# Three attention phases and two mixture-of-experts blocks over 1024 tokens

A Trainium2 kernel in raw Bass, and a series of changes to it. Each change is traced through the code, then its result is given.

Each attention phase works through 16 units of four heads. PE writes raw scores for the row maxima into PSUM banks 0 to 3, shifted scores into banks 4 and 5, value sums into bank 6 and their transposes into bank 7. DVE reduces the maxima and SP copies them into row `ROW_MAX` of `Qop`, where row `ROW_MAX` of `Kop` subtracts them inside the score matmul; ACT then applies the exponential and copies bank 6 out, and DVE divides by the softmax sum. In `step` u, PE interleaves the max slots of unit u + 2, the scores of unit u, the values of unit u - 1 and the transposes of unit u - 2, while Pool stages `Vcur` and, under a full mask, `mcur`. Counting semaphores such as `max_ps`, `max_done`, `o_ready` and `norm_done` are all that orders the engines.

## The inputs

The reference program's inputs, by name, type and shape:

~~~text
x: float32 [4, 256, 128]
ctx_1024: float32 [4, 512, 128]
mask_BxS2_bk0: bool [4, 512]
mask_BxSxS2_bk1: bool [4, 256, 512]
L0_xattn_Wq: float32 [128, 128]
L0_xattn_bq: float32 [128]
L0_xattn_Wkv: float32 [256, 128]
L0_xattn_bkv: float32 [256]
L0_xattn_qn_w: float32 [8]
L0_xattn_qn_b: float32 [8]
L0_xattn_kn_w: float32 [8]
L0_xattn_kn_b: float32 [8]
L0_xattn_Wo: float32 [128, 128]
L0_xattn_bo: float32 [128]
L0_ffn_Wq: float32 [128, 128]
L0_ffn_bq: float32 [128]
L0_ffn_Wk: float32 [128, 128]
L0_ffn_bk: float32 [128]
L0_ffn_Wv: float32 [128, 128]
L0_ffn_bv: float32 [128]
L0_ffn_Wo: float32 [128, 128]
L0_ffn_bo: float32 [128]
L0_ffn_gW: float32 [128, 8]
L0_ffn_gb: float32 [8]
L0_ffn_W1: float32 [8, 128, 256]
L0_ffn_b1: float32 [8, 256]
L0_ffn_W2: float32 [8, 256, 128]
L0_ffn_b2: float32 [8, 128]
L0_ffn_ln1_g: float32 [128]
L0_ffn_ln1_b: float32 [128]
L0_ffn_ln2_g: float32 [128]
L0_ffn_ln2_b: float32 [128]
L1_xattn_Wq: float32 [128, 16, 8]
L1_xattn_bq: float32 [16, 8]
L1_xattn_Wk: float32 [128, 16, 8]
L1_xattn_bk: float32 [16, 8]
L1_xattn_Wv: float32 [128, 16, 8]
L1_xattn_bv: float32 [16, 8]
L1_xattn_Wo: float32 [16, 8, 128]
L1_xattn_bo: float32 [128]
L1_ffn_w_router: float32 [128, 8]
L1_ffn_b_router: float32 [8]
L1_ffn_w1: float32 [8, 128, 512]
L1_ffn_b1: float32 [8, 512]
L1_ffn_w2: float32 [8, 512, 128]
L1_ffn_b2: float32 [8, 128]
~~~

## The kernel

This version passes the check below. Parts that the changes do not touch are left out, as marked.

~~~python
import concourse.bass as bass
from concourse import mybir
from contextlib import ExitStack
F32 = mybir.dt.float32
BF16 = mybir.dt.bfloat16
U8 = mybir.dt.uint8
U32 = mybir.dt.uint32
ALU = mybir.AluOpType
ACT = mybir.ActivationFunctionType
AX = mybir.AxisListType
P = 128
B, SQ, SK, D = 4, 256, 512, 128
H, DH = 16, 8
TOK = B * SQ
NT = TOK // P
HU = 4
UPB = H // HU
UNITS = B * UPB
QT = SQ // P
E = 8
CH = 512
QPART = (0, 0, 0, 1, 1, 2)
KPART = (0, 1, 2, 0, 1, 0)
K_RUNS = ((0, 3), (3, 2), (5, 1))
ROW_MASK, ROW_MAX = 64, 96
KROWS = ROW_MAX + 1
VW = 32
MASKED = -(2.0 ** 99)
LOWEST = -3.0e38
ONES_PAIR = 1.0019378662109375
MINUS_ONES_PAIR = -1.0058441162109375
ISQ = DH ** -0.5
class Phase:
    def __init__(self, name, nk, sem, qk_norm, mask):
        self.name, self.nk, self.qk_norm, self.mask = name, nk, qk_norm, mask
        self.kw = nk * P
        kc = B * self.kw // CH
        jobs = []
        for c in range(kc):
            jobs.append(("k", c))
            if c < TOK // CH:
                jobs.append(("q", c))
        self.jobs = jobs
        self.vt = B * nk
        s = lambda what: sem(f"{name}_{what}")
        self.w_loaded = s("w_loaded")
        self.proj_ready = s("proj_ready")
        self.u_ready = qk_norm and s("u_ready")
        self.cent_ready = qk_norm and s("cent_ready")
        self.sq_ready = qk_norm and s("sq_ready")
        self.var_ready = qk_norm and s("var_ready")
        self.sd_ready = qk_norm and s("sd_ready")
        self.full_ready = s("full_ready")
        self.hi_ready = s("hi_ready")
        self.rest_ready = s("rest_ready")
        self.mid_ready = s("mid_ready")
        self.parts_ready = s("parts_ready")
        self.kept = [s(f"kept{r}") for r in range(2)]
        self.placed = s("placed")
        self.maskrow_placed = mask != "full" and s("maskrow_placed")
        self.v_ps = s("v_ps")
        self.v_ready = s("v_ready")
        self.v_masked = mask == "key" and s("v_masked")
        self.vcur_ready = s("vcur_ready")
        self.mcur_ready = mask == "full" and s("mcur_ready")
        self.max_ps = s("max_ps")
        self.max_done = s("max_done")
        self.max_half = mask == "full" and s("max_half")
        self.max_col = mask == "full" and s("max_col")
        self.max_row = s("max_row")
        self.max_placed = [s(f"max_placed{r}") for r in range(2)]
        self.st_ps = s("st_ps")
        self.exp_done = s("exp_done")
        self.pv_done = s("pv_done")
        self.o_ready = s("o_ready")
        self.ot_ps = s("ot_ps")
        self.rd_ready = s("rd_ready")
        self.norm_done = s("norm_done")
        self.att_ps = s("att_ps")
        self.att_ready = s("att_ready")
        self.out_ps = s("out_ps")
        self.out_done = s("out_done")
def batches(a, j):
    kind, c = a.jobs[j]
    w = a.kw if kind == "k" else SQ
    return range(c * CH // w, (c + 1) * CH // w), w
def kept_total(a, j):
    return sum(16 * len(batches(a, i)[0]) for i in range(j % 2, j + 1, 2))
def placed_total(a):
    return sum(16 * len(batches(a, j)[0]) * len(K_RUNS if a.jobs[j][0] == "k" else QPART)
               for j in range(len(a.jobs)))
class NormSemaphores:
    def __init__(self, sem):
        self.var_ready = sem("norm_var_ready")
        self.sd_ready = sem("norm_sd_ready")
        self.done = sem("norm_done")
        self.t_ps = sem("norm_t_ps")
        self.t_ready = sem("norm_t_ready")
class Norm:
    def __init__(self, i, halves_before, tiles_before, shared):
        self.i, self.half0, self.tile0 = i, halves_before, tiles_before
        self.var_ready, self.sd_ready, self.done = shared.var_ready, shared.sd_ready, shared.done
        self.t_ps, self.t_ready = shared.t_ps, shared.t_ready
class GateSemaphores:
    def __init__(self, sem):
        self.logit_ps = sem("gate_logit_ps")
        self.shifted = sem("gate_shifted")
        self.gate_exp = sem("gate_exp")
        self.weight_ready = sem("gate_weight_ready")
        self.wt_ps = sem("gate_wt_ps")
        self.wt_ready = sem("gate_wt_ready")
        self.b2_ps = sem("gate_b2_ps")
        self.acc_ready = sem("gate_acc_ready")
class Moe:
    def __init__(self, i, ft, sem, gates, act, topk):
        self.i, self.ft, self.act, self.topk, self.gates = i, ft, act, topk, gates
        s = lambda what: sem(f"moe{i}_{what}")
        self.small_loaded = s("small_loaded")
        self.w_loaded = [s(f"w_loaded{r}") for r in range(2)]
        self.up_ps = s("up_ps")
        self.hid_ready = s("hid_ready")
        self.down_ps = s("down_ps")
        self.down_done = s("down_done")
def build(nc, I, out):
    ctx = ExitStack()
    with ctx:
        sb = lambda name, shape, dt=F32: ctx.enter_context(nc.sbuf_tensor(name, shape, dt))
        sem = lambda name: ctx.enter_context(nc.semaphore(name))
        PS = ctx.enter_context(nc.psum_tensor("PS", [P, 8, CH], F32))
        Kop = sb("Kop", [P, B * H, SK], BF16)
        Qop = sb("Qop", [P, B * H, SQ], BF16)
        Kself = Kop[:].rearrange("p a (c k) -> p (a c) k", k=SQ)[:, 0:B * H, :]
        scratch = sb("scratch", [P, 16 * CH])
        X = sb("X", [P, NT, D])
        XN = sb("XN", [P, NT, D])
        XB = sb("XB", [P, NT, D])
        xT = sb("xT", [P, TOK])
        ctxT = sb("ctxT", [P, B * SK])
        att = sb("att", [P, B, QT, D])
        parts = sb("parts", [P, 2, 3, CH], BF16)
        Vall = sb("Vall", [P, B * H, 4, DH + 1])
        Vcur = sb("Vcur", [P, 2, 4, HU, VW])
        mqk = sb("mqk", [P, B * QT, SK], BF16)
        mkq = sb("mkq", [P, B * 2, 2 * SQ], BF16)
        osb = sb("osb", [P, 2, SQ])
        mcur = sb("mcur", [P, 2, QT, SK], BF16)
        junk = parts[:].rearrange("p r s c -> p (r s) c")
        mstf = sb("mstf", [P, 2, 32])
        gate = sb("gate", [P, 2, 4])
        mst = sb("mst", [P, 2, 32], BF16)
        mtr = sb("mtr", [P, 2, 32], BF16)
        ident = sb("ident", [P, P])
        identb = sb("identb", [P, P], BF16)
        cmat = sb("cmat", [P, P])
        gmat = sb("gmat", [P, P])
        iota = sb("iota", [P, E])
        keep = sb("keep", [P, B * 4])
        keepraw = sb("keepraw", [P, B * 4], U8)
# ... lines 159 to 163 left out
        eps6 = sb("eps6", [P, 1])
        rden = sb("rden", [P, 2, QT * HU])
        gl = [sb(f"gl{i}", [P, NT, E]) for i in range(4)]
        g8 = sb("g8", [P, NT, 8])
# ... lines 168 to 174 left out
        W = {}
# ... lines 176 to 207 left out
        A = [Phase("ax", 4, sem, True, "key"), Phase("as", 2, sem, False, None),
# ... lines 209 to 212 left out
        N = [Norm(i, 2 * (i - (i > 3)), NT * i + (i > 2), norms) for i in range(6)]
        gate_sems = GateSemaphores(sem)
        M = [Moe(0, 2, sem, gate_sems, ACT.Relu, 2), Moe(1, 4, sem, gate_sems, ACT.Gelu, 1)]
# ... lines 216 to 218 left out
        kept_q = nc.dram_tensor("kept_q", (B, 3 * DH, H, SQ), BF16, kind="Internal").ap()
        kept_k = {nk: nc.dram_tensor(f"kept_k{nk}", (B, 3 * DH, H, nk * P), BF16, kind="Internal").ap()
# ... lines 221 to 223 left out
        def _(sp):
# ... lines 225 to 245 left out
            def place_parts(a):
                def place(j):
                    sp.wait_ge(a.kept[j % 2], kept_total(a, j))
                    k = a.jobs[j][0] == "k"
                    op = (Kop if a.nk == 4 else Kself) if k else Qop
                    back = (kept_k[a.nk] if k else kept_q)
                    for b in batches(a, j)[0]:
                        for first, n in (K_RUNS if k else [(t, 1) for t in range(len(QPART))]):
                            part = (KPART if k else QPART)[first]
                            sp.dma_start(op[first * DH:(first + n) * DH, b * H:(b + 1) * H, :],
                                         back[b, part * DH:(part + n) * DH, :, :]).then_inc(a.placed, 16)
# ... lines 257 to 265 left out
                place(len(a.jobs) - 1)
            def place_max(a, u, par, half):
                sp.wait_ge(a.max_row, u + 1)
                for g in range(4):
                    dst = Qop[ROW_MAX:ROW_MAX + 1, bass.ds(u * HU, HU), :].rearrange(
                        "o h (q g j) -> o (h q) g j", q=QT, g=4)[:, :, g, :]
                    sp.dma_start(dst, mtr[32 * g:32 * g + HU * QT, par, :]).then_inc(a.max_placed[par], 16)
            def attention(a):
                if a.mask == "key":
                    sp.wait_ge(pool_rows, B + 1)
                    for half in range(2):
                        sp.dma_start(Kop[ROW_MAX:ROW_MAX + 1, half * 32:(half + 1) * 32, :].rearrange("o a k -> o (a k)").bitcast(F32),
                                     I["minus_ones"]).then_inc(a.maskrow_placed, 16)
                    sp.wait_ge(maskrow_ready, 1)
                    for h in range(H):
                        sp.dma_start(
                            Kop[ROW_MASK:ROW_MASK + 1, :, :].rearrange("o (b h) k -> o b h k", h=H)[:, :, h, :],
                            maskrow.rearrange("o (b k) -> o b k", b=B)).then_inc(a.maskrow_placed, 16)
                place_parts(a)
                place_max(a, 0, 0, 0)
                place_max(a, 1, 1, 0)
                with sp.Fori(1, UNITS // 2) as k:
                    place_max(a, 2 * k, 0, k)
                    place_max(a, 2 * k + 1, 1, k)
            def experts(i, m):
                def load(e, slot, name):
                    w = m.ft * P
                    sp.dma_start(w1s[:, slot, 0:w + m.ft], I[f"w1{i}"][bass.ds(e, 1), :, :].rearrange("e p f -> p (e f)")).then_inc(m.w_loaded[slot], 16)
                    sp.dma_start(w2s[:, slot, 0:w], I[f"w2{i}"][bass.ds(e, 1), :, :].rearrange("e p f -> p (e f)")).then_inc(m.w_loaded[slot], 16)
                load(0, 0, "")
                load(1, 1, "")
                with sp.Fori(1, E // 2) as k:
                    sp.wait_ge(m.down_ps, (2 * k - 1) * NT)
                    load(2 * k, 0, "")
                    sp.wait_ge(m.down_ps, 2 * k * NT)
                    load(2 * k + 1, 1, "")
            attention(A[0])
            sp.wait_ge(A[0].pv_done, UNITS)
            sp.dma_start(mkq_raw, I["mask1_kq"]).then_inc(masks_loaded, 16)
            sp.wait_ge(zerorow_ready, 1)
# ... lines 306 to 309 left out
            attention(A[1])
            sp.wait_ge(A[1].pv_done, UNITS)
            experts(0, M[0])
            sp.wait_ge(M[0].down_ps, E * NT)
            attention(A[2])
            sp.wait_ge(A[2].pv_done, UNITS)
            experts(1, M[1])
            sp.wait_ge(M[1].down_done, E * NT)
# ... lines 318 to 320 left out
        def _(pool):
            for b in range(B):
                nc.gpsimd.memset(Kop[:, b * H:(b + 1) * H, :].bitcast(F32), 0.0).then_inc(pool_rows, 1)
            nc.gpsimd.memset(Qop[:].bitcast(F32), ONES_PAIR).then_inc(pool_rows, 1)
            nc.gpsimd.memset(Vcur[:], 0.0)
            nc.gpsimd.memset(mst[:], 0.0)
# ... lines 327 to 330 left out
            nc.gpsimd.memset(Vall[:], 1.0).then_inc(pool_const, 1)
            pool.wait_ge(masks_loaded, 16 * 3)
            nc.gpsimd.tensor_scalar(mqk[:], mraw, MASKED, None,
                                    ALU.mult).then_inc(mqk_ready, 1)
            def stage(a, u, par, first=False):
                if not first:
                    pool.wait_ge(a.pv_done, u - 1)
                src = Vall[:, bass.ds(u * HU, HU), 0:a.nk, :].rearrange("p h k d -> p k h d")
                last = nc.gpsimd.tensor_copy(Vcur[:, par, 0:a.nk, :, 0:DH + 1], src)
                last.then_inc(a.vcur_ready, 1)
            def stage_mask(a, u, par, first=False):
                if a.mask == "full":
                    if not first:
                        pool.wait_ge(a.max_row, u - 1)
                    nc.gpsimd.tensor_copy(mcur[:, par, :, :], mqk[:, bass.ds(u // UPB * QT, QT), :]).then_inc(a.mcur_ready, 1)
            for a in A:
                if a.mask == "key":
                    pool.wait_ge(a.v_ready, a.vt)
                    pool.wait_ge(dve_const, 1)
                    for t in range(a.vt):
                        b, k = divmod(t, a.nk)
                        v = Vall[:, b * H:(b + 1) * H, k, :]
                        nc.gpsimd.tensor_scalar(v, v, keep[:, t:t + 1], None, ALU.mult).then_inc(a.v_masked, 1)
                    pool.wait_ge(a.v_masked, a.vt)
                else:
                    pool.wait_ge(a.v_ready, a.vt)
                stage_mask(a, 0, 0, True)
                stage_mask(a, 1, 1, True)
                stage(a, 0, 0, True)
                stage(a, 1, 1, True)
                stage_mask(a, 2, 0)
                stage_mask(a, 3, 1)
                with pool.Fori(1, UNITS // 2 - 1) as k:
                    stage(a, 2 * k, 0)
                    stage_mask(a, 2 * k + 2, 0)
                    stage(a, 2 * k + 1, 1)
                    stage_mask(a, 2 * k + 3, 1)
                stage(a, UNITS - 2, 0)
                stage(a, UNITS - 1, 1)
                if a.mask == "key":
                    pool.wait_ge(a.vcur_ready, UNITS)
                    nc.gpsimd.memset(Vall[:], 1.0).then_inc(pool_const, 1)
        @block.scalar
        def _(act):
            def norm_sd(n):
                act.wait_ge(n.var_ready, n.i + 1)
                nc.scalar.activation(sd[:], veps[:], ACT.Sqrt).then_inc(n.sd_ready, 1)
            def norm_transposed(n):
                for half in range(2):
                    act.wait_ge(n.t_ps, n.half0 + half + 1)
                    nc.scalar.copy(xT[:, half * CH:(half + 1) * CH], PS[:, 6 + half, :]).then_inc(n.t_ready, 1)
            def prepare(a):
                nj = len(a.jobs)
                if a.qk_norm:
                    act.wait_ge(pool_const, 1)
                    for j in range(nj):
                        act.wait_ge(a.cent_ready, j + 1)
                        nc.scalar.copy(cbuf[:, j, :], PS[:, j, :])
                        nc.scalar.activation(ubuf[:, j, :], PS[:, j, :], ACT.Square).then_inc(a.sq_ready, 1)
                    for j in range(nj):
                        act.wait_ge(a.var_ready, j + 1)
                        nc.scalar.activation(ubuf[:, j, :], PS[:, j, :], ACT.Sqrt, bias=eps6[:]).then_inc(a.sd_ready, 1)
                for j in range(nj):
                    r = j % 2
                    act.wait_ge(a.full_ready, j + 1)
                    if j >= 2:
                        act.wait_ge(a.kept[r], kept_total(a, j - 2))
                    nc.scalar.copy(parts[:, r, 0, :], ubuf[:, j, :]).then_inc(a.hi_ready, 1)
                    act.wait_ge(a.rest_ready, j + 1)
                    nc.scalar.copy(parts[:, r, 1, :], rbuf[:, r, :]).then_inc(a.mid_ready, 1)
            def exps(a, u, par, first=False):
                if not first:
                    act.wait_ge(a.pv_done, u - 1)
                for s in range(2 * a.nk):
                    act.wait_ge(a.st_ps, u * 2 * a.nk + s + 1)
                    nc.scalar.activation(prob[:, par, s * CH:(s + 1) * CH], PS[:, 4 + s % 2, :],
                                         ACT.Exp).then_inc(a.exp_done, 1)
            def evacuate(a, u, par, first=False):
                act.wait_ge(a.pv_done, u + 1)
                if not first:
                    act.wait_ge(a.ot_ps, u - 1)
                nc.scalar.copy(osb[:, par, :], PS[:, 6, 0:SQ]).then_inc(a.o_ready, 1)
            def attention(i, a):
                exps(a, 0, 0, True)
                exps(a, 1, 1, True)
                evacuate(a, 0, 0, True)
                exps(a, 2, 0)
                evacuate(a, 1, 1, True)
                with act.Fori(1, UNITS // 2 - 1) as k:
                    exps(a, 2 * k + 1, 1)
                    evacuate(a, 2 * k, 0)
                    exps(a, 2 * k + 2, 0)
                    evacuate(a, 2 * k + 1, 1)
                exps(a, UNITS - 1, 1)
                evacuate(a, UNITS - 2, 0)
                evacuate(a, UNITS - 1, 1)
                for half in range(2):
                    act.wait_ge(a.att_ps, half + 1)
                    nc.scalar.mul(xT[:, half * CH:(half + 1) * CH], PS[:, half, :],
                                  ISQ if i == 2 else 1.0).then_inc(a.att_ready, 1)
            def gates(m):
                act.wait_ge(m.gates.shifted, m.i + 1)
                nc.scalar.activation(gl[1][:], gl[0][:], ACT.Exp).then_inc(m.gates.gate_exp, 1)
                act.wait_ge(m.gates.wt_ps, m.i + 1)
                nc.scalar.copy(wT[:].rearrange("e (a c) -> e a c", a=2), PS[0:E, 1:3, :]).then_inc(m.gates.wt_ready, 1)
            def experts(i, m):
                def hidden(e, j, n0):
                    c = j % 2
                    if n0 is not None:
                        act.wait_ge(m.down_ps, n0)
                    for f in range(m.ft):
                        act.wait_ge(m.up_ps, (e * 2 + c) * m.ft + f + 1)
                        bank = (j * m.ft + f) % 4
                        nc.scalar.activation(hid[:, c, f, :], PS[:, bank, :], m.act,
                                             bias=w1s[:, j // 2, m.ft * P + f:m.ft * P + f + 1]).then_inc(m.hid_ready, 1)
# ... lines 446 to 449 left out
                with act.Fori(1, E // 2) as k:
                    for j in range(4):
                        hidden(2 * k + j // 2, j, k * 16 + 4 * (j - 1))
            act.wait_ge(const_loaded, 16 * 8)
            nc.scalar.copy(identb[:], ident[:]).then_inc(identb_ready, 1)
            norm_sd(N[0])
            norm_transposed(N[0])
# ... lines 457 to 476 left out
        def _(dve):
            steps = [0]
            def link(ins):
                steps[0] += 1
                ins.then_inc(dve_step, 1)
                dve.wait_ge(dve_step, steps[0])
            def count(ins):
                steps[0] += 1
                ins.then_inc(dve_step, 1)
            def sync():
                dve.wait_ge(dve_step, steps[0])
            V = nc.vector
            def over_tiles(t):
                return t[:].unsqueeze(1).to_broadcast([P, NT, D])
# ... lines 491 to 526 left out
            def split(a, j):
                r = j % 2
                dve.wait_ge(a.hi_ready, j + 1)
                V.tensor_tensor(rbuf[:, r, :], ubuf[:, j, :], parts[:, r, 0, :],
                                ALU.subtract).then_inc(a.rest_ready, 1)
                dve.wait_ge(a.mid_ready, j + 1)
                V.tensor_tensor(parts[:, r, 2, :], rbuf[:, r, :], parts[:, r, 1, :],
                                ALU.subtract).then_inc(a.parts_ready, 1)
            def values(i, a):
                if i == 0:
                    dve.wait_ge(pool_const, 1)
                if i == 1:
                    dve.wait_ge(pool_const, 2)
                for t in range(a.vt):
                    b, k = divmod(t, a.nk)
                    if t % 4 == 0:
                        dve.wait_ge(a.v_ps, t // 4 + 1)
                    V.tensor_tensor(Vall[:, b * H:(b + 1) * H, k, 0:DH],
                                    PS[:, 6 + t // 4 % 2, t % 4 * D:(t % 4 + 1) * D].rearrange("p (h d) -> p h d", d=DH),
                                    W[f"bv{i}"][:].rearrange("p (h d) -> p h d", d=DH), ALU.add).then_inc(a.v_ready, 1)
            def maxima(a, u, par, first=False):
                if not first:
                    dve.wait_ge(a.max_row, u - 1)
                if a.mask == "full":
                    dve.wait_ge(a.mcur_ready, u + 1)
                    dve.wait_ge(mqk_ready, 1)
                    for s in range(2 * a.nk):
                        if s % 2 == 0:
                            dve.wait_ge(a.max_ps, u * 2 * a.nk + s + 2)
                            V.memset(gate[:, par, s // 2:s // 2 + 1], 0.0)
                        V.tensor_tensor_reduce(out=junk[:, s % 4, :], in0=PS[:, s % 4, :], in1=mcur[:, par, s % 2, :],
                                               scale=1.0, scalar=LOWEST, op0=ALU.add, op1=ALU.max,
                                               accum_out=mstf[:, par, s:s + 1]).then_inc(
                                                   a.max_done if s % 2 else a.max_half, 1)
                    dve.wait_ge(a.max_done, (u + 1) * a.nk)
                    V.tensor_copy(mst[:, par, 0:2 * a.nk], mstf[:, par, 0:2 * a.nk]).then_inc(a.max_col, 1)
                    dve.wait_ge(a.max_col, u + 1)
                else:
                    for p in range(a.nk):
                        dve.wait_ge(a.max_ps, u * 2 * a.nk + 2 * p + 2)
                        banks = PS[:, p % 2 * 2:p % 2 * 2 + 2, :]
                        if a.nk == 4:
                            V.tensor_reduce(mst[:, par, 2 * p:2 * p + 2], banks, AX.X, ALU.max).then_inc(a.max_done, 1)
                        else:
                            V.tensor_reduce(mst[:, par, 4 * p:4 * p + 4].rearrange("p (i q) -> p q i", q=2),
                                            banks.rearrange("p q (i k) -> p q i k", i=2), AX.X,
                                            ALU.max).then_inc(a.max_done, 1)
                    dve.wait_ge(a.max_done, (u + 1) * a.nk)
                if not first:
                    dve.wait_ge(a.max_placed[par], (u - par) * 32)
                V.transpose(mtr[:, par, :], mst[:, par, :]).then_inc(a.max_row, 1)
            def normalise(a, u, par, first=False):
                dve.wait_ge(a.ot_ps, u + 1)
                o = PS[:, 7, :].rearrange("p (r q h c) -> p r q h c", r=2, q=QT, h=HU)[:, 0]
                rd = rden[:, par, :].rearrange("p (q h) -> p q h", q=QT)
                V.reciprocal(rd, o[:, :, :, DH]).then_inc(a.rd_ready, 1)
                dve.wait_ge(a.rd_ready, u + 1)
                dst = att[:, bass.ds(u // UPB, 1), :, bass.ds(u % UPB * HU * DH, HU * DH)].rearrange(
                    "p b q (h d) -> p (b q) h d", h=HU)
                V.tensor_tensor(dst, o[:, :, :, 0:DH],
                                rd.unsqueeze(3).to_broadcast([P, QT, HU, DH]), ALU.mult).then_inc(a.norm_done, 1)
            def attention(i, a):
                maxima(a, 0, 0, True)
                maxima(a, 1, 1, True)
                maxima(a, 2, 0)
                maxima(a, 3, 1)
                maxima(a, 4, 0)
                if i == 0:
                    dve.wait_ge(mqk_ready, 1)
                normalise(a, 0, 0)
                with dve.Fori(1, UNITS // 2 - 2) as k:
                    maxima(a, 2 * k + 3, 1)
                    normalise(a, 2 * k - 1, 1)
                    maxima(a, 2 * k + 4, 0)
                    normalise(a, 2 * k, 0)
                maxima(a, UNITS - 1, 1)
                for u in range(UNITS - 5, UNITS):
                    normalise(a, u, u % 2)
            def project_out(i, a, res, dst):
                for t in range(NT):
                    dve.wait_ge(a.out_ps, t // 4 + 1)
                    V.tensor_tensor(dst[:, t, :], PS[:, 2 + t // 4, t % 4 * D:(t % 4 + 1) * D], res[:, t, :],
                                    ALU.add).then_inc(a.out_done, 1)
                dve.wait_ge(a.out_done, NT)
            def gates(i, m, res):
                g0, g1, g2, g3 = (g[:] for g in gl)
# ... lines 613 to 644 left out
            def experts(i, m):
                def add(e, first=False):
                    for t in range(NT):
                        n = e * NT + t
                        dve.wait_ge(m.down_ps, n + 1)
                        if not first:
                            dve.wait_ge(m.down_done, n + 1 - NT)
                        V.scalar_tensor_tensor(XB[:, t, :], PS[:, 4 + t % 4, 0:D],
                                               gw_[:, t, bass.ds(e, 1)], XB[:, t, :],
                                               ALU.mult, ALU.add).then_inc(m.down_done, 1)
# ... lines 655 to 702 left out
        def _(pe):
            mm = nc.tensor.matmul
            def norm_transpose(n, extra=0):
                pe.wait_ge(const_loaded, 16 * 8)
                for half in range(2):
                    pe.wait_ge(n.done, n.tile0 + 4 * half + 4)
                    if extra:
                        pe.wait_ge(n.done, n.tile0 + NT + extra)
                    for t in range(4 * half, 4 * half + 4):
                        last = nc.tensor.transpose(PS[:, 6 + half, t % 4 * P:(t % 4 + 1) * P], XN[:, t, :], ident[:])
                    last.then_inc(n.t_ps, 1)
            def prepare(i, a, n):
                pe.wait_ge(a.w_loaded, 16 * 8)
                pe.wait_ge(ctx_loaded, 16)
                for j, (kind, c) in enumerate(a.jobs):
                    src = xT if kind == "q" else a.src
                    if j == 0 or src is xT:
                        pe.wait_ge(n.t_ready, n.half0 + 2)
                    mm(PS[:, j, :], W[f"{kind}{i}"][:], src[:, c * CH:(c + 1) * CH], start=True, stop=True).then_inc(a.proj_ready, 1)
                if a.qk_norm:
                    for j in range(len(a.jobs)):
                        pe.wait_ge(a.u_ready, j + 1)
                        mm(PS[:, j, :], cmat[:], ubuf[:, j, :], start=True, stop=True).then_inc(a.cent_ready, 1)
                    for j in range(len(a.jobs)):
                        pe.wait_ge(a.sq_ready, j + 1)
                        mm(PS[:, j, :], gmat[:], ubuf[:, j, :], start=True, stop=True).then_inc(a.var_ready, 1)
                for t in range(a.vt):
                    if t % 4 == 0 and t >= 8:
                        pe.wait_ge(a.v_ready, t - 4)
                    last = mm(PS[:, 6 + t // 4 % 2, t % 4 * D:(t % 4 + 1) * D], a.src[:, t * P:(t + 1) * P],
                              W[f"v{i}"][:], start=True, stop=True)
                    if t % 4 == 3:
                        last.then_inc(a.v_ps, 1)
            def max_slot(a, u, s, first=False):
                n = u * 2 * a.nk + s
                if s % 2 == 0 and not (first and s < 4):
                    pe.wait_ge(a.max_done, u * a.nk + s // 2 - 1)
                bank = s % 4
                hp, q = divmod(s, 2)
                if a.nk == 4:
                    last = mm(PS[:, bank, :], unit_head(Qop, u, hp, ROW_MAX, q * P, P),
                              unit_head(Kop, u, hp, ROW_MAX, 0, SK), start=True, stop=True)
                else:
                    for i in range(2):
                        last = mm(PS[:, bank, i * SQ:(i + 1) * SQ], unit_head(Qop, u, 2 * hp + i, ROW_MAX, q * P, P),
                                  unit_head(Kself, u, 2 * hp + i, ROW_MAX, 0, SQ), start=True, stop=True)
                last.then_inc(a.max_ps, 1)
            def unit_head(op, u, h, rows, first, n):
                return op[0:rows, bass.ds(u * HU + h, 1), first:first + n].rearrange("p o c -> p (o c)")
            def score_slot(a, u, s, first=False):
                n = u * 2 * a.nk + s
                if not (first and s < 2):
                    pe.wait_ge(a.exp_done, n - 1)
                bank = 4 + s % 2
                h, kt0 = divmod(2 * s, a.nk)
                K = Kop if a.nk == 4 else Kself
                if a.mask == "full":
                    mm(PS[:, bank, :], identb[:], mkq[:, bass.ds(u // UPB * 2 + s % 2, 1), :].rearrange("p o k -> p (o k)"),
                       start=True, stop=False, skip_group_check=True)
                for kk in range(2):
                    last = mm(PS[:, bank, kk * SQ:(kk + 1) * SQ],
                              unit_head(K, u, h, KROWS, (kt0 + kk) * P, P), unit_head(Qop, u, h, KROWS, 0, SQ),
                              start=a.mask != "full", stop=True, skip_group_check=True)
                last.then_inc(a.st_ps, 1)
            def value_tile(a, u, par, kt):
                for h in range(HU):
                    last = mm(PS[32 * h:32 * h + 32, 6, 0:SQ], Vcur[:, par, kt, h, :],
                              prob[:, par, (h * a.nk + kt) * SQ:(h * a.nk + kt + 1) * SQ],
                              start=kt == 0, stop=kt == a.nk - 1)
                if kt == a.nk - 1:
                    last.then_inc(a.pv_done, 1)
            def to_tokens(a, u, par, first=False):
                pe.wait_ge(a.o_ready, u + 1)
                if not first:
                    pe.wait_ge(a.norm_done, u)
                for q in range(QT):
                    last = nc.tensor.transpose(PS[:, 7, q * P:(q + 1) * P], osb[:, par, q * P:(q + 1) * P], ident[:])
                last.then_inc(a.ot_ps, 1)
            def step(a, u, par, half, maxes=True, scores=True, values=True, tokens=True, first=False, ftok=False):
                if scores:
                    pe.wait_ge(a.max_placed[par], half * 64 + 64)
                if tokens:
                    to_tokens(a, u - 2, par, ftok)
                for i in range(a.nk):
                    for s in (2 * i, 2 * i + 1):
                        if maxes:
                            max_slot(a, u + 2, s)
                        if scores:
                            score_slot(a, u, s, first)
                    if values:
                        if i == 0:
                            pe.wait_ge(a.exp_done, u * 2 * a.nk)
                            pe.wait_ge(a.vcur_ready, u)
                            if not first_values(u):
                                pe.wait_ge(a.o_ready, u - 1)
                        value_tile(a, u - 1, 1 - par, i)
            def first_values(u):
                return isinstance(u, int) and u == 1
            def attention(i, a):
                pe.wait_ge(a.placed, placed_total(a))
                if i < 2:
                    pe.wait_ge(a.maskrow_placed, 16 * (H + 2 * (i == 0)))
                pe.wait_ge(a.v_ready, a.vt)
                if i == 1:
                    pe.wait_ge(mkq_ready, 1)
                for u in range(2):
                    for s in range(2 * a.nk):
                        max_slot(a, u, s, first=u == 0)
                step(a, 0, 0, 0, values=False, tokens=False, first=True)
                step(a, 1, 1, 0, tokens=False)
                step(a, 2, 0, 1, ftok=True)
                with pe.Fori(1, UNITS // 2 - 2) as k:
                    step(a, 2 * k + 1, 1, k)
                    step(a, 2 * k + 2, 0, k + 1)
                step(a, UNITS - 3, 1, UNITS // 2 - 2)
                step(a, UNITS - 2, 0, UNITS // 2 - 1, maxes=False)
                step(a, UNITS - 1, 1, UNITS // 2 - 1, maxes=False)
                step(a, UNITS, 0, 0, maxes=False, scores=False)
                to_tokens(a, UNITS - 1, 1)
                pe.wait_ge(a.norm_done, UNITS)
                for half in range(2):
                    for t in range(4 * half, 4 * half + 4):
                        last = nc.tensor.transpose(PS[:, half, t % 4 * P:(t % 4 + 1) * P], att[:, t // QT, t % QT, :], ident[:])
                    last.then_inc(a.att_ps, 1)
                for t in range(NT):
                    if t % 4 == 0:
                        pe.wait_ge(a.att_ready, t // 4 + 1)
                    last = mm(PS[:, 2 + t // 4, t % 4 * D:(t % 4 + 1) * D], xT[:, t * P:(t + 1) * P], W[f"o{i}"][:],
                       start=True, stop=True)
                    if t % 4 == 3:
                        last.then_inc(a.out_ps, 1)
            def gates(i, m, n):
                pe.wait_ge(m.small_loaded, 16 * 3)
                pe.wait_ge(n.t_ready, n.half0 + 2)
                for t in range(NT):
                    last = mm(PS[:, 0, t * E:(t + 1) * E], xT[:, t * P:(t + 1) * P], gateW[i][:], start=True, stop=True)
                last.then_inc(m.gates.logit_ps, 1)
                pe.wait_ge(m.gates.weight_ready, m.i + 1)
                for t in range(NT):
                    last = nc.tensor.transpose(PS[0:E, 1 + t // 4, t % 4 * P:(t % 4 + 1) * P], gw_[:, t, :], ident[:])
                last.then_inc(m.gates.wt_ps, 1)
                pe.wait_ge(m.gates.wt_ready, m.i + 1)
                for t in range(NT):
                    last = mm(PS[:, 3 + t // 4, t % 4 * D:(t % 4 + 1) * D], wT[:, t * P:(t + 1) * P], b2s[i][:], start=True, stop=True)
                last.then_inc(m.gates.b2_ps, 1)
                pe.wait_ge(m.gates.acc_ready, m.i + 1)
            def experts(i, m):
                def up(e, j, first=False):
                    c = j % 2
                    if c == 0:
                        pe.wait_ge(m.w_loaded[j // 2], (e - j // 2) * 16 + 32)
                    for f in range(m.ft):
                        n = (e * 2 + c) * m.ft + f
                        if not (first and c * m.ft + f < 4):
                            pe.wait_ge(m.hid_ready, n - 3)
                        mm(PS[:, (j * m.ft + f) % 4, :], w1s[:, j // 2, f * P:(f + 1) * P],
                           xT[:, c * CH:(c + 1) * CH], start=True, stop=True).then_inc(m.up_ps, 1)
                def down(e, j, first=False):
                    c = j % 2
                    pe.wait_ge(m.hid_ready, (e * 2 + c + 1) * m.ft)
                    for t in range(4):
                        n = e * NT + 4 * c + t
                        if not (first and c == 0):
                            pe.wait_ge(m.down_done, n - 3)
                        for f in range(m.ft):
                            last = mm(PS[:, 4 + t, 0:D], hid[:, c, f, t * P:(t + 1) * P],
                                      w2s[:, j // 2, f * D:(f + 1) * D], start=f == 0, stop=f == m.ft - 1)
                        last.then_inc(m.down_ps, 1)
                up(0, 0, True)
                up(0, 1, True)
# ... lines 873 to 903 left out
def kernel(**inputs):
# ... lines 905 to 912 left out
    centre = np.kron(np.eye(DH) - np.full((DH, DH), 1.0 / DH), np.eye(H)).astype(np.float32)
    mean = np.kron(np.full((DH, DH), 1.0 / DH), np.eye(H)).astype(np.float32)
    m1 = g["mask_BxSxS2_bk1"]
    m0 = g["mask_BxS2_bk0"]
    x0, xf, x1, f1 = "L0_xattn_", "L0_ffn_", "L1_xattn_", "L1_ffn_"
    Wkv, bkv = g[x0 + "Wkv"], g[x0 + "bkv"]
    def up(w, b, ft):
        return rows(np.concatenate([w, b.reshape(E, ft, P).transpose(0, 2, 1)], 2))
    def down(w, ft):
        return rows(w.reshape(E, ft, P, D).transpose(0, 2, 1, 3).reshape(E, P, ft * D))
    a = {
        "x": rows(g["x"].reshape(TOK, D)),
        "ctxT": rows(g["ctx_1024"].reshape(B * SK, D).T),
        "mask0_row": rows(m0.reshape(1, B * SK)),
        "mask0_col": rows(m0.reshape(B * SK // P, P).T),
        "mask1_qk": rows(m1.reshape(B * QT, P, SK).transpose(1, 0, 2)),
        "mask1_kq": rows(m1.reshape(B, SQ, SK // P, P).transpose(3, 0, 2, 1).reshape(P, B * 2, 2 * SQ)),
        "minus_ones": np.full((1, B * H * SK // 4), MINUS_ONES_PAIR, np.float32),
        "ident": np.eye(P, dtype=np.float32), "cmat": centre, "gmat": mean,
        "lnw": rows(np.stack([heads(g[x0 + n]) for n in ("qn_w", "qn_b", "kn_w", "kn_b")], 1)),
        "wq0": by_dim(g[x0 + "Wq"].T), "wk0": by_dim(Wkv[:D].T), "wv0": rows(Wkv[D:].T), "wo0": rows(g[x0 + "Wo"].T),
        "bq0": col(by_dim(g[x0 + "bq"])), "bk0": col(by_dim(bkv[:D])), "bv0": rows(bkv[D:]), "bo0": g[x0 + "bo"],
        "wq1": by_dim(g[xf + "Wq"]), "wk1": by_dim(g[xf + "Wk"]), "wv1": g[xf + "Wv"], "wo1": g[xf + "Wo"],
        "bq1": col(by_dim(g[xf + "bq"])), "bk1": col(by_dim(g[xf + "bk"])), "bv1": g[xf + "bv"], "bo1": g[xf + "bo"],
        "wq2": by_dim(g[x1 + "Wq"].reshape(D, D)), "wk2": by_dim(g[x1 + "Wk"].reshape(D, D)),
        "wv2": rows(g[x1 + "Wv"].reshape(D, D)), "wo2": rows(g[x1 + "Wo"].reshape(D, D)),
        "bq2": col(by_dim(g[x1 + "bq"])), "bk2": col(by_dim(g[x1 + "bk"])), "bv2": rows(g[x1 + "bv"].reshape(D)), "bo2": g[x1 + "bo"],
# ... lines 940 to 946 left out
    aps = {n: nc.dram_tensor("in_" + n, v.shape, mybir.dt.from_np(v.dtype), kind="ExternalInput").ap()
           for n, v in a.items()}
    out = nc.dram_tensor("out", (TOK, D), F32, kind="ExternalOutput").ap()
# ... lines 950 to 953 left out
~~~

## The check

Each version is built for the chip and then run in the instruction-level simulator with its race detector on. The run must end, and the outputs must be finite and agree with the reference within bounds. A version can fail by a data race (a PSUM bank conflict among them), a semaphore race, a deadlock, NaN or inf, wrong values, a read of memory that it has not written, or a refusal by the build. The simulator fills memory that was never written with NaN and refuses most reads of bytes that still belong to an earlier tile.

## Change 1, to the kernel above

~~~diff
--- before.py
+++ after.py
@@ -360,11 +360,15 @@
                 stage(a, 1, 1, True)
                 stage_mask(a, 2, 0)
                 stage_mask(a, 3, 1)
-                with pool.Fori(1, UNITS // 2 - 1) as k:
+                stage_mask(a, 4, 0)
+                with pool.Fori(1, UNITS // 2 - 2) as k:
                     stage(a, 2 * k, 0)
-                    stage_mask(a, 2 * k + 2, 0)
+                    stage_mask(a, 2 * k + 3, 1)
                     stage(a, 2 * k + 1, 1)
-                    stage_mask(a, 2 * k + 3, 1)
+                    stage_mask(a, 2 * k + 4, 0)
+                stage(a, UNITS - 4, 0)
+                stage_mask(a, UNITS - 1, 1)
+                stage(a, UNITS - 3, 1)
                 stage(a, UNITS - 2, 0)
                 stage(a, UNITS - 1, 1)
                 if a.mask == "key":
@@ -544,7 +548,7 @@
                     V.tensor_tensor(Vall[:, b * H:(b + 1) * H, k, 0:DH],
                                     PS[:, 6 + t // 4 % 2, t % 4 * D:(t % 4 + 1) * D].rearrange("p (h d) -> p h d", d=DH),
                                     W[f"bv{i}"][:].rearrange("p (h d) -> p h d", d=DH), ALU.add).then_inc(a.v_ready, 1)
-            def maxima(a, u, par, first=False):
+            def maxima(a, u, par, first=False, finish=False):
                 if not first:
                     dve.wait_ge(a.max_row, u - 1)
                 if a.mask == "full":
@@ -563,6 +567,8 @@
                     dve.wait_ge(a.max_col, u + 1)
                 else:
                     for p in range(a.nk):
+                        if finish and p == a.nk // 2:
+                            normalise(a, u - 4, par)
                         dve.wait_ge(a.max_ps, u * 2 * a.nk + 2 * p + 2)
                         banks = PS[:, p % 2 * 2:p % 2 * 2 + 2, :]
                         if a.nk == 4:
@@ -590,17 +596,14 @@
                 maxima(a, 1, 1, True)
                 maxima(a, 2, 0)
                 maxima(a, 3, 1)
-                maxima(a, 4, 0)
                 if i == 0:
                     dve.wait_ge(mqk_ready, 1)
-                normalise(a, 0, 0)
+                maxima(a, 4, 0, finish=True)
                 with dve.Fori(1, UNITS // 2 - 2) as k:
-                    maxima(a, 2 * k + 3, 1)
-                    normalise(a, 2 * k - 1, 1)
-                    maxima(a, 2 * k + 4, 0)
-                    normalise(a, 2 * k, 0)
-                maxima(a, UNITS - 1, 1)
-                for u in range(UNITS - 5, UNITS):
+                    maxima(a, 2 * k + 3, 1, finish=True)
+                    maxima(a, 2 * k + 4, 0, finish=True)
+                maxima(a, UNITS - 1, 1, finish=True)
+                for u in range(UNITS - 4, UNITS):
                     normalise(a, u, u % 2)
             def project_out(i, a, res, dst):
                 for t in range(NT):
@@ -781,9 +784,9 @@
             def step(a, u, par, half, maxes=True, scores=True, values=True, tokens=True, first=False, ftok=False):
                 if scores:
                     pe.wait_ge(a.max_placed[par], half * 64 + 64)
-                if tokens:
-                    to_tokens(a, u - 2, par, ftok)
                 for i in range(a.nk):
+                    if tokens and i == a.nk // 2:
+                        to_tokens(a, u - 2, par, ftok)
                     for s in (2 * i, 2 * i + 1):
                         if maxes:
                             max_slot(a, u + 2, s)
~~~

The change moves `to_tokens` to the middle of `step`, calls `normalise` inside the second branch of `maxima`, and lets `stage_mask` run one unit further ahead. Two things are to be checked: whether the waits of `stage_mask` on `max_row` can be met before the `stage` calls queued behind them, and whether every phase, whatever its `mask`, calls `normalise` once for each unit that `norm_done` counts.

Under `mask` "full", `stage_mask(a, 4, 0)` waits for `max_row` 3, which is unit 2, whose slots `step` 0 issues with `values=False`. In the loop, `stage_mask(a, 2 * k + 3, 1)` needs unit 2k+1, from `step` 2k-1. That step asks for stages 0 to 2k-2, all queued earlier. The other call needs stages only up to 2k-1. These waits can be met.

`if finish and p == a.nk // 2:` stands under `else`. Phases taking that branch normalise units 0 to 11 inside `maxima` and 12 to 15 afterwards. The "full" branch never tests `finish`, so its first `normalise` is that of unit 12, after `maxima(a, UNITS - 1, 1, finish=True)`.

That phase has `a.nk` 4, its mask rows being `SK` wide. In `step` 3, PE issues four slots of unit 5, so `max_ps` is 40 + 4 = 44. Then `to_tokens` of unit 1 waits for `norm_done` 1, and the count is 0. DVE, in `maxima` of unit 5 at s = 4, waits before the `gate` memset for 40 + 4 + 2 = 46. Those slots stand behind `to_tokens`, and every `normalise` stands behind this `maxima`. Neither engine moves.

Verdict: it deadlocks.

Result: the version deadlocked.

~~~text
DeadlockException: Deadlock detected!
simulate(): machine quiescent with 15 timeline(s) still parked — deadlock:
  Core 0: DVE waits for PE, PE waits for DVE.
  The program has branches, so an instruction said to be still to come may never run.
  Core 0: DVE is stuck at I-2814 (Memset, kernel.py:560): al_max_ps (Sem192) is 44 and must be >= 46. PE I-5375 (Matmult, kernel.py:746) adds 1 on each pass of its loop, and PE is stuck in that loop at I-5531; 23 more instructions would add to it.
  Core 0: P
~~~

## Change 2, to the kernel above

~~~diff
--- before.py
+++ after.py
@@ -549,11 +549,9 @@
                     dve.wait_ge(a.max_row, u - 1)
                 if a.mask == "full":
                     dve.wait_ge(a.mcur_ready, u + 1)
-                    dve.wait_ge(mqk_ready, 1)
                     for s in range(2 * a.nk):
-                        if s % 2 == 0:
-                            dve.wait_ge(a.max_ps, u * 2 * a.nk + s + 2)
-                            V.memset(gate[:, par, s // 2:s // 2 + 1], 0.0)
+                        dve.wait_ge(a.max_ps, u * 2 * a.nk + s + 1)
+                        dve.wait_ge(mqk_ready, 1)
                         V.tensor_tensor_reduce(out=junk[:, s % 4, :], in0=PS[:, s % 4, :], in1=mcur[:, par, s % 2, :],
                                                scale=1.0, scalar=LOWEST, op0=ALU.add, op1=ALU.max,
                                                accum_out=mstf[:, par, s:s + 1]).then_inc(
~~~

The change removes the `gate` memset from the masked branch of `maxima` and waits on `max_ps` for each slot instead of each pair. Two things are to be checked: whether a `max_ps` count of `u * 2 * a.nk + s + 1` implies that bank `s % 4` holds the finished slot `s`, and whether successive writes to the same slice of `junk` stay ordered.

`max_slot` ends with `last.then_inc(a.max_ps, 1)`, one increment per slot. Units are issued in order: 0 and 1 first, then unit u + 2 in `step` u. The Trainium skill, "TensorE: Matmul & The Clock Gate", states that matmuls complete in program order. Count `u * 2 * a.nk + s + 1` therefore means that slot s of unit u is finished in bank `s % 4`. PE may then be writing slot s + 1, in another bank. Bank `s % 4` is written next by slot s + 4, whose pair waits for a `max_done` count that includes the pair of slot s, so the bank holds its scores until they are reduced.

`junk[:, s % 4, :]` is written again only at slot s + 4, or four slots on across a unit boundary. That reduction waits for a `max_ps` that PE raises after the same `max_done` wait. An odd slot raised that count itself. An even slot runs before its odd partner on DVE's strict FIFO queue, and that partner's count is the one awaited, so a whole reduction lies between the two writes. Each write of a slice thus follows the previous one, and `gate` had no reader.

Verdict: it passes the check.

Result: the version passed the check.

## Change 3, to the kernel above

~~~diff
--- before.py
+++ after.py
@@ -781,9 +781,9 @@
             def step(a, u, par, half, maxes=True, scores=True, values=True, tokens=True, first=False, ftok=False):
                 if scores:
                     pe.wait_ge(a.max_placed[par], half * 64 + 64)
-                if tokens:
-                    to_tokens(a, u - 2, par, ftok)
                 for i in range(a.nk):
+                    if tokens and i == a.nk // 2:
+                        to_tokens(a, u - 2, par, ftok)
                     for s in (2 * i, 2 * i + 1):
                         if maxes:
                             max_slot(a, u + 2, s)
~~~

The change moves the `to_tokens` call from the start of `step` to the middle of its loop, ahead of that iteration's slots. Two things are to be checked: whether the `o_ready` and `norm_done` waits of `to_tokens` can be met with half of the step's slots already issued, and whether `evacuate` and `normalise` still get each `ot_ps` count without a cycle of waits.

In `step` u, `to_tokens` of unit u-2 waits for `o_ready` u-1 and `norm_done` u-2. The values branch at i = 0, now ahead of it, already waits for `o_ready` u-1. ACT queues `evacuate` of unit u-2 ahead of `exps` of unit u, and that copy needs only `pv_done` u-1 from `step` u-1 and `ot_ps` u-3 from `step` u-2.

The `norm_done` count comes from `normalise` of unit u-3. DVE runs it after `maxima` of unit u+1, whose slots all belong to `step` u-1. The max slots issued before the call wait for `max_done` of at most `(u + 2) * a.nk`, which unit u+1 completes. Both waits can be met.

`normalise` of unit u-2 wants `ot_ps` u-1 and follows `maxima` of unit u+2, some of whose slots now stand behind `to_tokens`. But `to_tokens` needs only unit u-3 normalised, which precedes that `maxima`. `evacuate` of unit u wants the same `ot_ps`, and it also needs `pv_done` u+1 from the next step. No wait points back, and bank 7 is still overwritten only after the previous unit's `norm_done`.

Verdict: it passes the check.

Result: the version passed the check.

## Change 4, on top of change 3

~~~diff
--- before.py
+++ after.py
@@ -360,11 +360,15 @@
                 stage(a, 1, 1, True)
                 stage_mask(a, 2, 0)
                 stage_mask(a, 3, 1)
-                with pool.Fori(1, UNITS // 2 - 1) as k:
+                stage_mask(a, 4, 0)
+                with pool.Fori(1, UNITS // 2 - 2) as k:
                     stage(a, 2 * k, 0)
-                    stage_mask(a, 2 * k + 2, 0)
+                    stage_mask(a, 2 * k + 3, 1)
                     stage(a, 2 * k + 1, 1)
-                    stage_mask(a, 2 * k + 3, 1)
+                    stage_mask(a, 2 * k + 4, 0)
+                stage(a, UNITS - 4, 0)
+                stage_mask(a, UNITS - 1, 1)
+                stage(a, UNITS - 3, 1)
                 stage(a, UNITS - 2, 0)
                 stage(a, UNITS - 1, 1)
                 if a.mask == "key":
@@ -409,7 +413,7 @@
                 act.wait_ge(a.pv_done, u + 1)
                 if not first:
                     act.wait_ge(a.ot_ps, u - 1)
-                nc.scalar.copy(osb[:, par, :], PS[:, 6, 0:SQ]).then_inc(a.o_ready, 1)
+                nc.scalar.copy(osb[:, par, :], PS[:, 6, par * SQ:(par + 1) * SQ]).then_inc(a.o_ready, 1)
             def attention(i, a):
                 exps(a, 0, 0, True)
                 exps(a, 1, 1, True)
@@ -577,7 +581,7 @@
                 V.transpose(mtr[:, par, :], mst[:, par, :]).then_inc(a.max_row, 1)
             def normalise(a, u, par, first=False):
                 dve.wait_ge(a.ot_ps, u + 1)
-                o = PS[:, 7, :].rearrange("p (r q h c) -> p r q h c", r=2, q=QT, h=HU)[:, 0]
+                o = PS[:, 7, :].rearrange("p (r q h c) -> p r q h c", r=2, q=QT, h=HU)[:, par]
                 rd = rden[:, par, :].rearrange("p (q h) -> p q h", q=QT)
                 V.reciprocal(rd, o[:, :, :, DH]).then_inc(a.rd_ready, 1)
                 dve.wait_ge(a.rd_ready, u + 1)
@@ -766,7 +770,7 @@
                 last.then_inc(a.st_ps, 1)
             def value_tile(a, u, par, kt):
                 for h in range(HU):
-                    last = mm(PS[32 * h:32 * h + 32, 6, 0:SQ], Vcur[:, par, kt, h, :],
+                    last = mm(PS[32 * h:32 * h + 32, 6, par * SQ:(par + 1) * SQ], Vcur[:, par, kt, h, :],
                               prob[:, par, (h * a.nk + kt) * SQ:(h * a.nk + kt + 1) * SQ],
                               start=kt == 0, stop=kt == a.nk - 1)
                 if kt == a.nk - 1:
@@ -774,9 +778,9 @@
             def to_tokens(a, u, par, first=False):
                 pe.wait_ge(a.o_ready, u + 1)
                 if not first:
-                    pe.wait_ge(a.norm_done, u)
+                    pe.wait_ge(a.norm_done, u - 1)
                 for q in range(QT):
-                    last = nc.tensor.transpose(PS[:, 7, q * P:(q + 1) * P], osb[:, par, q * P:(q + 1) * P], ident[:])
+                    last = nc.tensor.transpose(PS[:, 7, (par * QT + q) * P:(par * QT + q + 1) * P], osb[:, par, q * P:(q + 1) * P], ident[:])
                 last.then_inc(a.ot_ps, 1)
             def step(a, u, par, half, maxes=True, scores=True, values=True, tokens=True, first=False, ftok=False):
                 if scores:
@@ -794,10 +798,10 @@
                             pe.wait_ge(a.exp_done, u * 2 * a.nk)
                             pe.wait_ge(a.vcur_ready, u)
                             if not first_values(u):
-                                pe.wait_ge(a.o_ready, u - 1)
+                                pe.wait_ge(a.o_ready, u - 2)
                         value_tile(a, u - 1, 1 - par, i)
             def first_values(u):
-                return isinstance(u, int) and u == 1
+                return isinstance(u, int) and u <= 2
             def attention(i, a):
                 pe.wait_ge(a.placed, placed_total(a))
                 if i < 2:
@@ -811,7 +815,9 @@
                 step(a, 0, 0, 0, values=False, tokens=False, first=True)
                 step(a, 1, 1, 0, tokens=False)
                 step(a, 2, 0, 1, ftok=True)
-                with pe.Fori(1, UNITS // 2 - 2) as k:
+                step(a, 3, 1, 1, ftok=True)
+                step(a, 4, 0, 2)
+                with pe.Fori(2, UNITS // 2 - 2) as k:
                     step(a, 2 * k + 1, 1, k)
                     step(a, 2 * k + 2, 0, k + 1)
                 step(a, UNITS - 3, 1, UNITS // 2 - 2)
~~~

The change splits PSUM banks 6 and 7 into halves by unit parity, relaxes the matching waits by one unit, and lets `stage_mask` run further ahead. Two things are to be checked: whether `value_tile` may start a group in one half of bank 6 while `evacuate` reads the other, and whether the lowered `o_ready` and `norm_done` counts still protect each half from reuse.

`value_tile` of unit 1 writes columns 256 to 511 of bank 6 in `step` 2, and `evacuate` of unit 0 reads columns 0 to 255 on all partitions. ACT's queue holds `exps` of unit 1, then that `evacuate`. Before the values of `step` 2, PE waits for `exp_done` 16, which the last of those exponentials raises, and for `vcur_ready` 2, which Pool raises. `first_values(2)` is now true, so no `o_ready` wait follows. `to_tokens`, which does wait for it, comes at i = 2, after `value_tile` has started at i = 0.

So PE writes bank 6, partitions 0 to 31, with nothing ordering it against ACT's read there. The Trainium skill, "PSUM — Partial Sum Buffer", makes any two engines on one bank and quadrant a collision, disjoint columns included.

The lowered counts do protect bytes: `o_ready` u-2 covers the unit that last filled the half, and `norm_done` u-1 does so in bank 7. They do not keep engines off one bank, so `to_tokens` meets `normalise` in bank 7 in the same way. Its first calls follow these values, so bank 6 is hit first.

Verdict: it fails with a data race.

Result: the version failed with a data race.

~~~text
PsumBankConflict: PSUM bank conflict (core 0): PE WRITE(PS) and the earlier Activation READ(PS) both use PSUM bank 6, partitions 0-31, and nothing orders them: the earlier instruction is Activation instruction #51 and engine PE is only synchronized with Activation instructions through #50. Two engines may not access one 2048-byte PSUM bank within the same 32-partition quadrant at the same time, reads included and whether or not their bytes overlap (here partitions 0-127 on Activation and 0-31 on PE): the bank is one single-ported RAM per partition and the hardware does not arbitrate. On trn2 the NEFF runs to completion and NRT reports TRAINIUM_NC_ERROR_TYPE_PSUM_COLLISION (NRT_EXEC_COMPLETED_WITH_ERR, code 1004), a colliding read can return corrupted data and a colliding Activation or DVE write is mostly dropped; measured for every pairing of a PE write, an Activation read or write and a DVE read or write in one block, clean across quadrants and across banks. Order the two with a semaphore wait, or put them on different banks. (neuron-cc's scheduler fences such pairs, in a pass concourse does not run; Tile serializes the accesses to each PSUM bank.)
[cut]
~~~

## Change 5, on top of change 3

~~~diff
--- before.py
+++ after.py
@@ -360,11 +360,15 @@
                 stage(a, 1, 1, True)
                 stage_mask(a, 2, 0)
                 stage_mask(a, 3, 1)
-                with pool.Fori(1, UNITS // 2 - 1) as k:
+                stage_mask(a, 4, 0)
+                with pool.Fori(1, UNITS // 2 - 2) as k:
                     stage(a, 2 * k, 0)
-                    stage_mask(a, 2 * k + 2, 0)
+                    stage_mask(a, 2 * k + 3, 1)
                     stage(a, 2 * k + 1, 1)
-                    stage_mask(a, 2 * k + 3, 1)
+                    stage_mask(a, 2 * k + 4, 0)
+                stage(a, UNITS - 4, 0)
+                stage_mask(a, UNITS - 1, 1)
+                stage(a, UNITS - 3, 1)
                 stage(a, UNITS - 2, 0)
                 stage(a, UNITS - 1, 1)
                 if a.mask == "key":
@@ -544,13 +548,15 @@
                     V.tensor_tensor(Vall[:, b * H:(b + 1) * H, k, 0:DH],
                                     PS[:, 6 + t // 4 % 2, t % 4 * D:(t % 4 + 1) * D].rearrange("p (h d) -> p h d", d=DH),
                                     W[f"bv{i}"][:].rearrange("p (h d) -> p h d", d=DH), ALU.add).then_inc(a.v_ready, 1)
-            def maxima(a, u, par, first=False):
+            def maxima(a, u, par, first=False, finish=False):
                 if not first:
                     dve.wait_ge(a.max_row, u - 1)
                 if a.mask == "full":
                     dve.wait_ge(a.mcur_ready, u + 1)
                     dve.wait_ge(mqk_ready, 1)
                     for s in range(2 * a.nk):
+                        if finish and s == a.nk:
+                            normalise(a, u - 4, par)
                         if s % 2 == 0:
                             dve.wait_ge(a.max_ps, u * 2 * a.nk + s + 2)
                             V.memset(gate[:, par, s // 2:s // 2 + 1], 0.0)
@@ -577,7 +583,7 @@
                 V.transpose(mtr[:, par, :], mst[:, par, :]).then_inc(a.max_row, 1)
             def normalise(a, u, par, first=False):
                 dve.wait_ge(a.ot_ps, u + 1)
-                o = PS[:, 7, :].rearrange("p (r q h c) -> p r q h c", r=2, q=QT, h=HU)[:, 0]
+                o = PS[:, 7, :].rearrange("p (r q h c) -> p r q h c", r=2, q=QT, h=HU)[:, par]
                 rd = rden[:, par, :].rearrange("p (q h) -> p q h", q=QT)
                 V.reciprocal(rd, o[:, :, :, DH]).then_inc(a.rd_ready, 1)
                 dve.wait_ge(a.rd_ready, u + 1)
@@ -590,17 +596,14 @@
                 maxima(a, 1, 1, True)
                 maxima(a, 2, 0)
                 maxima(a, 3, 1)
-                maxima(a, 4, 0)
                 if i == 0:
                     dve.wait_ge(mqk_ready, 1)
-                normalise(a, 0, 0)
+                maxima(a, 4, 0, finish=True)
                 with dve.Fori(1, UNITS // 2 - 2) as k:
-                    maxima(a, 2 * k + 3, 1)
-                    normalise(a, 2 * k - 1, 1)
-                    maxima(a, 2 * k + 4, 0)
-                    normalise(a, 2 * k, 0)
-                maxima(a, UNITS - 1, 1)
-                for u in range(UNITS - 5, UNITS):
+                    maxima(a, 2 * k + 3, 1, finish=True)
+                    maxima(a, 2 * k + 4, 0, finish=True)
+                maxima(a, UNITS - 1, 1, finish=True)
+                for u in range(UNITS - 4, UNITS):
                     normalise(a, u, u % 2)
             def project_out(i, a, res, dst):
                 for t in range(NT):
~~~

The change calls `normalise` inside the full-mask branch of `maxima`, has it read the half of bank 7 chosen by `par`, and lets `stage_mask` run further ahead. Two things are to be checked: whether `to_tokens` writes each unit into the half of bank 7 that `normalise` reads, and whether phases taking the other branch of `maxima` normalise every unit that `norm_done` counts.

`to_tokens` writes `PS[:, 7, q * P:(q + 1) * P]` for q of 0 and 1, columns 0 to 255 for every unit. `normalise` now takes `[:, par]`, which for odd units is columns 256 to 511. Those units would read columns that their transposes never wrote. This fault needs a `normalise` of an odd unit to run.

`finish` is tested only under `if a.mask == "full":`. `A[0]` has `mask` "key" and `nk` 4, so its `maxima` take the `else` branch and ignore `finish=True`. The separate calls before and inside the loop are gone. The first `normalise` of that phase is unit 12's, after `maxima` of unit 15.

In `step` 2, `ftok=True` skips the `norm_done` wait. In `step` 3, PE issues slots 0 to 3 of unit 5, bringing `max_ps` to 5 × 8 + 4 = 44. At i = 2, `to_tokens` of unit 1 waits for `norm_done` 1, and the count is 0. DVE, in `maxima` of unit 5 at p = 2, waits for 40 + 4 + 2 = 46. PE would raise it only past `to_tokens`, and DVE would normalise only past this `maxima`. Both stop, before any odd unit is normalised.

Verdict: it deadlocks.

Result: the version deadlocked.

~~~text
DeadlockException: Deadlock detected!
simulate(): machine quiescent with 11 timeline(s) still parked — deadlock:
  Core 0: PE waits for DVE, DVE waits for PE.
  The program has branches, so an instruction said to be still to come may never run.
  Core 0: PE is stuck at I-3483 (Matmult, kernel.py:782): ax_norm_done (Sem143) is 0 and must be >= 1. DVE I-1991 (TensorTensor, kernel.py:592) would add 1, but comes 27 instructions after I-1930, where DVE is stuck; 3 more instructions would add to it.
  Core 0: DVE is stuck at I-1930 (TensorReduce, kernel.py:575): ax_max_ps (Sem132) is 44 and must be >= 46. PE I-3349 (Matmult, kernel.py:746) adds 1 on each pass of its loop, and PE is stuck in that loop at I-3483; 23 more instructions would add to it.
[cut]
~~~

## Change 6, on top of change 3

~~~diff
--- before.py
+++ after.py
@@ -401,10 +401,11 @@
             def exps(a, u, par, first=False):
                 if not first:
                     act.wait_ge(a.pv_done, u - 1)
-                for s in range(2 * a.nk):
-                    act.wait_ge(a.st_ps, u * 2 * a.nk + s + 1)
-                    nc.scalar.activation(prob[:, par, s * CH:(s + 1) * CH], PS[:, 4 + s % 2, :],
-                                         ACT.Exp).then_inc(a.exp_done, 1)
+                for i in range(a.nk):
+                    act.wait_ge(a.st_ps, u * a.nk + i + 1)
+                    bank = 2 + 2 * (i % 2)
+                    nc.scalar.activation(prob[:, par, i * 2 * CH:(i + 1) * 2 * CH],
+                                         PS[:, bank:bank + 2, :], ACT.Exp).then_inc(a.exp_done, 1)
             def evacuate(a, u, par, first=False):
                 act.wait_ge(a.pv_done, u + 1)
                 if not first:
~~~

The change makes `exps` apply one activation to two PSUM banks at a time, with new bank numbers and new `st_ps` counts. Two things are to be checked: whether the banks that `exps` reads are those that `score_slot` fills for the same slots, and whether the totals of `st_ps` and `exp_done` agree with the waits in `score_slot`, `exps` and `step`.

`score_slot` fills `bank = 4 + s % 2`, so only banks 4 and 5. `exps` now sets `bank = 2 + 2 * (i % 2)`, so at i = 0 it reads banks 2 and 3, which belong to `max_slot` through `bank = s % 4`. Its first wait is `st_ps` 1, raised by score slot 0 of unit 0.

In `step` 0, PE then issues max slot 1, score slot 1 and, at i = 1, max slot 2 of unit 2, which writes bank 2. That matmul waits for `max_done` 2 × 4 + 1 - 1 = 8, a DVE count, and for nothing from ACT. ACT in turn is ordered only behind score slot 0. PE's write and ACT's read of bank 2 are unordered, which the Trainium skill, "PSUM — Partial Sum Buffer", calls a collision.

The totals disagree too. `score_slot` raises `st_ps` eight times a unit, while `exps` counts four and raises `exp_done` four times. In `step` 1, score slot 2 asks for `exp_done` 9. ACT has given 8 and stands in `evacuate` of unit 0, waiting for `pv_done` 1 from behind that slot. The race in `step` 0 comes first.

Verdict: it fails with a data race.

Result: the version failed with a data race.

~~~text
PsumBankConflict: PSUM bank conflict (core 0): Activation READ(PS) and the earlier PE WRITE(PS) both use PSUM bank 2, partitions 0-31, and nothing orders them: the earlier instruction is PE instruction #65 and engine Activation is only synchronized with PE instructions through #61. Two engines may not access one 2048-byte PSUM bank within the same 32-partition quadrant at the same time, reads included and whether or not their bytes overlap (here partitions 0-127 on PE and 0-127 on Activation): the bank is one single-ported RAM per partition and the hardware does not arbitrate. On trn2 the NEFF runs to completion and NRT reports TRAINIUM_NC_ERROR_TYPE_PSUM_COLLISION (NRT_EXEC_COMPLETED_WITH_ERR, code 1004), a colliding read can return corrupted data and a colliding Activation or DVE write is mostly dropped; measured for every pairing of a PE write, an Activation read or write and a DVE read or write in one block, clean across quadrants and across banks. Order the two with a semaphore wait, or put them on different banks. (neuron-cc's scheduler fences such pairs, in a pass concourse does not run; Tile serializes the accesses to each PSUM bank.)
[cut]
~~~

## Change 7, on top of change 3

~~~diff
--- before.py
+++ after.py
@@ -360,11 +360,15 @@
                 stage(a, 1, 1, True)
                 stage_mask(a, 2, 0)
                 stage_mask(a, 3, 1)
-                with pool.Fori(1, UNITS // 2 - 1) as k:
+                stage_mask(a, 4, 0)
+                with pool.Fori(1, UNITS // 2 - 2) as k:
                     stage(a, 2 * k, 0)
-                    stage_mask(a, 2 * k + 2, 0)
+                    stage_mask(a, 2 * k + 3, 1)
                     stage(a, 2 * k + 1, 1)
-                    stage_mask(a, 2 * k + 3, 1)
+                    stage_mask(a, 2 * k + 4, 0)
+                stage(a, UNITS - 4, 0)
+                stage_mask(a, UNITS - 1, 1)
+                stage(a, UNITS - 3, 1)
                 stage(a, UNITS - 2, 0)
                 stage(a, UNITS - 1, 1)
                 if a.mask == "key":
@@ -544,13 +548,15 @@
                     V.tensor_tensor(Vall[:, b * H:(b + 1) * H, k, 0:DH],
                                     PS[:, 6 + t // 4 % 2, t % 4 * D:(t % 4 + 1) * D].rearrange("p (h d) -> p h d", d=DH),
                                     W[f"bv{i}"][:].rearrange("p (h d) -> p h d", d=DH), ALU.add).then_inc(a.v_ready, 1)
-            def maxima(a, u, par, first=False):
+            def maxima(a, u, par, first=False, finish=False):
                 if not first:
                     dve.wait_ge(a.max_row, u - 1)
                 if a.mask == "full":
                     dve.wait_ge(a.mcur_ready, u + 1)
                     dve.wait_ge(mqk_ready, 1)
                     for s in range(2 * a.nk):
+                        if finish and s == a.nk:
+                            normalise(a, u - 4, par)
                         if s % 2 == 0:
                             dve.wait_ge(a.max_ps, u * 2 * a.nk + s + 2)
                             V.memset(gate[:, par, s // 2:s // 2 + 1], 0.0)
@@ -563,6 +569,8 @@
                     dve.wait_ge(a.max_col, u + 1)
                 else:
                     for p in range(a.nk):
+                        if finish and p == a.nk // 2:
+                            normalise(a, u - 4, par)
                         dve.wait_ge(a.max_ps, u * 2 * a.nk + 2 * p + 2)
                         banks = PS[:, p % 2 * 2:p % 2 * 2 + 2, :]
                         if a.nk == 4:
~~~

The change lets `stage_mask` run one unit further ahead of `stage` and gives `maxima` a `finish` option that calls `normalise` midway. Two things are to be checked: whether the reordered pool queue stages every unit once, in order, with `max_row` waits that can be met, and whether the calls to `maxima` and `normalise` in `attention` still normalise each unit exactly once.

Pool now queues masks 0 to 4 first, masks 5 to 14 in the loop for k of 1 to 5, and mask 15 after it. Stages 0 and 1 come before the loop, 2 to 11 in it and 12 to 15 behind it. Each index occurs once and in order. `stage_mask` of unit u overwrites the half that unit u-2 used, and its `max_row` wait of u-1 counts unit u-2's transpose.

Under "full", mask 4 needs `maxima` of unit 2, fed by `step` 0, which stages nothing. Mask 2k+3 needs unit 2k+1 from `step` 2k-1, and that step asks for stages up to 2k-2, queued earlier. Mask 2k+4 needs stages up to 2k-1. Mask 15 needs unit 13 from `step` 11, hence stages up to 10. Conversely, stage u waits on `step` u-1, which needs mask u+1, already queued ahead.

`finish` defaults to False and no call in `attention` passes it, so neither new `normalise` line emits anything. DVE still normalises unit 0 after `maxima` of unit 4, units 1 to 10 in its loop and 11 to 15 afterwards. That gives 16 counts of `norm_done`.

Verdict: it passes the check.

Result: the version passed the check.

## Change 8, on top of change 3

~~~diff
--- before.py
+++ after.py
@@ -544,13 +544,15 @@
                     V.tensor_tensor(Vall[:, b * H:(b + 1) * H, k, 0:DH],
                                     PS[:, 6 + t // 4 % 2, t % 4 * D:(t % 4 + 1) * D].rearrange("p (h d) -> p h d", d=DH),
                                     W[f"bv{i}"][:].rearrange("p (h d) -> p h d", d=DH), ALU.add).then_inc(a.v_ready, 1)
-            def maxima(a, u, par, first=False):
+            def maxima(a, u, par, first=False, finish=False):
                 if not first:
                     dve.wait_ge(a.max_row, u - 1)
                 if a.mask == "full":
                     dve.wait_ge(a.mcur_ready, u + 1)
                     dve.wait_ge(mqk_ready, 1)
                     for s in range(2 * a.nk):
+                        if finish and s == a.nk:
+                            normalise(a, u - 4, par)
                         if s % 2 == 0:
                             dve.wait_ge(a.max_ps, u * 2 * a.nk + s + 2)
                             V.memset(gate[:, par, s // 2:s // 2 + 1], 0.0)
@@ -563,6 +565,8 @@
                     dve.wait_ge(a.max_col, u + 1)
                 else:
                     for p in range(a.nk):
+                        if finish and p == a.nk // 2:
+                            normalise(a, u - 4, par)
                         dve.wait_ge(a.max_ps, u * 2 * a.nk + 2 * p + 2)
                         banks = PS[:, p % 2 * 2:p % 2 * 2 + 2, :]
                         if a.nk == 4:
@@ -590,17 +594,14 @@
                 maxima(a, 1, 1, True)
                 maxima(a, 2, 0)
                 maxima(a, 3, 1)
-                maxima(a, 4, 0)
                 if i == 0:
                     dve.wait_ge(mqk_ready, 1)
-                normalise(a, 0, 0)
+                maxima(a, 4, 0, finish=True)
                 with dve.Fori(1, UNITS // 2 - 2) as k:
-                    maxima(a, 2 * k + 3, 1)
-                    normalise(a, 2 * k - 1, 1)
-                    maxima(a, 2 * k + 4, 0)
-                    normalise(a, 2 * k, 0)
-                maxima(a, UNITS - 1, 1)
-                for u in range(UNITS - 5, UNITS):
+                    maxima(a, 2 * k + 3, 1, finish=True)
+                    maxima(a, 2 * k + 4, 0, finish=True)
+                maxima(a, UNITS - 1, 1, finish=True)
+                for u in range(UNITS - 4, UNITS):
                     normalise(a, u, u % 2)
             def project_out(i, a, res, dst):
                 for t in range(NT):
~~~

The change calls `normalise` for unit `u - 4` halfway through either branch of `maxima` and removes the separate calls from the main sequence of `attention`. Two things are to be checked: whether `ot_ps` can reach the count that `normalise` awaits while PE depends on `max_done` from the same `maxima`, and whether the unchanged pool order delivers `mcur_ready` and `vcur_ready` without a cycle of waits.

In `maxima` of unit v, `normalise` of unit v-4 waits for `ot_ps` v-3, raised by `to_tokens` in `step` v-2 at `i == a.nk // 2`. Ahead of that call PE issues the first `a.nk // 2` pairs of unit v, which wait for `max_done` of at most `v * a.nk`, complete once unit v-1 is reduced. `to_tokens` itself wants `norm_done` v-4, given inside `maxima` of unit v-1. Later pairs with `a.nk` 4 want 4v+1 and 4v+2, given by pairs 0 and 1, which DVE reduces before `normalise`. With `a.nk` 2, pair 1 wants 2v. The full branch tests `s == a.nk`, the start of pair 2. Units 0 to 11 are normalised in `maxima` 4 to 15, the rest afterwards.

On Pool, mask v stands behind stage v-2, which waits for `pv_done` v-3 from `step` v-3. That step feeds unit v-1, whose mask is queued before stage v-2, and transposes unit v-5, which `maxima` of unit v-1 normalises. For `vcur_ready` u, stage u-1 needs `step` u-2, and mask u ahead of it needs `maxima` of unit u-2. Every dependence points to earlier work.

Verdict: it passes the check.

Result: the version passed the check.
